# A change to a kernel

A Trainium2 kernel in raw Bass. Each change is traced through the code before it is run; then its result is given, and at the end why.

## The inputs

From the reference program:

~~~python
kernel_name = 'mk_cond_seq_d2_seqx_r8_be7c54'
~~~

The reference program's inputs, by name, type and shape:

~~~text
x: float32 [4, 256, 128]
cond_1024: float32 [4, 128]
L0_cond_norm1_w: float32 [128]
L0_cond_film1_w: float32 [128, 256]
L0_cond_film1_b: float32 [256]
L0_cond_q_w: float32 [128, 128]
L0_cond_q_b: float32 [128]
L0_cond_k_w: float32 [128, 128]
L0_cond_k_b: float32 [128]
L0_cond_v_w: float32 [128, 128]
L0_cond_v_b: float32 [128]
L0_cond_proj_w: float32 [128, 128]
L0_cond_proj_b: float32 [128]
L0_cond_norm2_w: float32 [128]
L0_cond_film2_w: float32 [128, 256]
L0_cond_film2_b: float32 [256]
L0_cond_mlp_w1: float32 [128, 512]
L0_cond_mlp_b1: float32 [512]
L0_cond_mlp_w2: float32 [512, 128]
L0_cond_mlp_b2: float32 [128]
L1_cond_W_ada: float32 [128, 128]
L1_cond_b_ada: float32 [128]
L1_cond_ln1_g: float32 [128]
L1_cond_ln1_b: float32 [128]
L1_cond_Wqkv: float32 [3072, 128]
L1_cond_qn_g: float32 [64]
L1_cond_qn_b: float32 [64]
L1_cond_kn_g: float32 [64]
L1_cond_kn_b: float32 [64]
L1_cond_Wout: float32 [128, 1024]
L1_cond_mlp_g: float32 [128]
L1_cond_mlp_b: float32 [128]
L1_cond_Wgate: float32 [8, 128]
L1_cond_fc1s: float32 [8, 512, 128]
L1_cond_b1s: float32 [8, 512]
L1_cond_fc2s: float32 [8, 128, 512]
L1_cond_b2s: float32 [8, 128]
~~~

## The kernel

This version passes the check below. Parts that the changes do not touch are left out, as marked.

~~~python
import concourse.bass as bass
from concourse import mybir
from contextlib import ExitStack
B, N, D = 4, 256, 128
TOK = B * N
P = 128
NT = TOK // P
TB = N // P
FF = 4 * D
FC = FF // P
H, HD = 16, 64
NP = H // 2
UP = 2 * B
E, DD = 8, 512
EC = DD // P
CAP = TOK // E
GR = P // E
VD = HD + 1
EPS0, EPS1 = 1e-6, 1e-5
SCALE0 = float(D) ** -0.5
COLS = {}
for _name, _n in (("norm1_w", 1), ("film1_b", 2), ("q_b", 1), ("k_b", 1), ("v_b", 1), ("norm2_w", 1),
                  ("film2_b", 2), ("mlp_b1", FC), ("b_ada", 1), ("ln1_g", 1), ("ln1_b", 1), ("qn_g", 1),
                  ("qn_b", 1), ("kn_g", 1), ("kn_b", 1), ("mlp_g", 1), ("mlp_b", 1), ("b1s", E * EC)):
    COLS[_name] = sum(n for _, n in COLS.values()), _n
NCOL = sum(n for _, n in COLS.values())
SHIFTS = [28] + list(range(24, -1, -4))
NR = len(SHIFTS)
CONST32 = {"ident": (0, P), "iota": (P, P), "step": (2 * P, NR)}
NCONST = 2 * P + NR
STAGES = 30
MEAN_WAVE, CENTRE_WAVE, HIGH_WAVE, LOW_WAVE = 9, 10, 18, 22
WAVES = STAGES + (1 + UP) // 2 + 1
NORM_SLOTS = [(2 * b + 2, 1, b) for b in range(B)]
SUM_SLOTS = [(2 * b + 3, 1, b) for b in range(B)]
TURN_SLOTS = [(2 * b + 5, 1, b) for b in range(B - 1)] + [(3, 0, B - 1)]
WOUT_PARTS = {3: [(0, 0), (0, 1)], 9: [(1, 5), (1, 6)], **{s: [(1, s - 4), (0, s - 2)] for s in range(4, 9)}}
HALVES = ((0, 0), (0, 1), (1, 0))
def in_range(p, dp):
    return not isinstance(p, int) or 0 <= p + dp < NP
def has_unit(p, s):
    return not isinstance(p, int) or 0 <= UP * p + s < UP * NP
def qkv_bank(p, t):
    return 3 if isinstance(p, int) and p == 0 and t % 2 == 0 else 4
def wait(eng, semaphore, value):
    if not isinstance(value, int) or value > 0:
        eng.wait_ge(semaphore, value)
def run_layers(eng, stages, once, slot_):
    for w in range(WAVES):
        for k, work in reversed(stages):
            if 0 <= w - k < B:
                work(w - k)
        if w in once:
            once[w]()
        for s in range(2, 2 + UP):
            if w == STAGES + (s - 1) // 2:
                slot_(-1, s)
    with eng.Fori(0, NP - 2) as p:
        for s in range(2, 2 + UP):
            slot_(p, s)
    for p in range(NP - 2, NP):
        for s in range(2, 2 + UP):
            slot_(p, s)
def conditioned_sequence_kernel(nc, x, cols, cond, film1_w, film2_w, wqkvp0, w_ada, mlp_w1, mlp_w2, rows,
                                wqkv, wout, wgate, fc1, fc2, b2s, const32, consti, constm, out):
    f32, bf16, f16, i32 = mybir.dt.float32, mybir.dt.bfloat16, mybir.dt.float16, mybir.dt.int32
    ALU, ACT, AX = mybir.AluOpType, mybir.ActivationFunctionType, mybir.AxisListType
    ds = bass.ds
    ctx = ExitStack()
    with ctx:
        def sb(name, shape, dt=f32):
            return ctx.enter_context(nc.sbuf_tensor(name, shape, dt))
        def sem(name):
            return ctx.enter_context(nc.semaphore(name))
        PS = ctx.enter_context(nc.psum_tensor("banks", [P, 8, 512], f32))
# ... lines 76 to 97 left out
        ident = c32[:, 0:P]
        mhalf = sb("mhalf", [P, 2 * 4])
        def col(name, i=0):
            o = COLS[name][0] + i
            return cols_sb[:, o:o + 1]
# ... lines 103 to 132 left out
        OH = reuse_b[:, :].bitcast(bf16).rearrange("p (t e c) -> p t e c", t=NT, e=E)
        def part(i):
            return reuse_c[:, i * TOK:(i + 1) * TOK]
        def rows_of(ap):
            return ap.rearrange("p (t d) -> p t d", d=D)
# ... lines 138 to 146 left out
        qk_raw = sb("qk_raw", [P, NT, 2 * P])
        qk_sq = sb("qk_sq", [P, TB, 2 * P])
        qk_ss = sb("qk_ss", [P, 8])
        qk_var = sb("qk_var", [P, 8])
        qk_rs = sb("qk_rs", [P, 8])
# ... lines 152 to 191 left out
        mhalf_rdy, xpb_rdy, x1b_rdy, ones_rdy, wsum_rdy, wc_rdy, w16_rdy, h16_rdy = (
            sem(n) for n in ("mhalf_rdy", "xpb_rdy", "x1b_rdy", "ones_rdy", "wsum_rdy", "wc_rdy", "w16_rdy",
                             "h16_rdy"))
        ph_rdy, v_copied = sem("ph_rdy"), sem("v_copied")
# ... lines 196 to 202 left out
        qkv_mm, qkv_copied, sq_rdy, qkss_rdy, var_rdy, rs1_rdy, qkn_rdy, qkt_mm, qk_rdy = (
            sem(n) for n in ("qkv_mm", "qkv_copied", "sq_rdy", "qkss_rdy", "var_rdy", "rs1_rdy", "qkn_rdy",
                             "qkt_mm", "qk_rdy"))
# ... lines 206 to 220 left out
        def tiles(t, b):
            return t[:, b * TB:(b + 1) * TB, :]
# ... lines 223 to 226 left out
        def _(sp):
            xv = x.rearrange("(t p) d -> p t d", p=P)
            for b in range(B):
                sp.dma_start(tiles(x0, b), tiles(xv, b)).then_inc(x_in[b], 16)
            sp.dma_start(w0[:, :, :], wqkvp0).then_inc(l0_in, 16)
            sp.dma_start(rows_sb[:, :, :], rows).then_inc(l0_in, 16)
            sp.dma_start(w1_sb[:, :], mlp_w1).then_inc(mlp_in, 16)
            sp.dma_start(w2_sb[:, :, :], mlp_w2).then_inc(mlp_in, 16)
            sp.dma_start(wqkv_sb[:, :, :, :], wqkv).then_inc(qkvw_in, 16)
            sp.dma_start(wout_sb[:, :, :], wout).then_inc(out_in, 16)
            sp.dma_start(wgate_sb[:, :], wgate).then_inc(out_in, 16)
            sp.dma_start(ci[:, :], consti).then_inc(out_in, 16)
            sp.dma_start(cm[:, :, :], constm).then_inc(out_in, 16)
            sp.dma_start(b2_sb[:, :, :], b2s).then_inc(fc_in, 16)
            sp.dma_start(fc2_sb[:, :, :, :], fc2).then_inc(fc_in, 16)
            sp.wait_ge(w16_rdy, 2)
            sp.dma_start(fc1_sb[:, :, :], fc1).then_inc(fc_in, 16)
            ov = out.rearrange("(t p) d -> p t d", p=P)
            for i in range(2):
                sp.wait_ge(out_rdy, i + 1)
                sp.dma_start(ov[:, 4 * i:4 * i + 4, :], y_out[:, 4 * i:4 * i + 4, :]).then_inc(out_st, 16)
            sp.wait_ge(out_st, 32)
        @block.gpsimd
        def _(pool):
            steps = [0]
            def rstd(dst, tmp, src, scale, eps, done):
                n = src.shape[1]
                nc.gpsimd.tensor_scalar(tmp, src, scale, eps, ALU.mult, ALU.add).then_inc(pool_step, 1)
                steps[0] += 1
                pool.wait_ge(pool_step, steps[0])
                nc.gpsimd.tensor_tensor(dst, tmp, mhalf[:, 0:n], ALU.pow).then_inc(done, 1)
            nc.gpsimd.memset(mhalf[:, :], -0.5).then_inc(mhalf_rdy, 1)
            nc.gpsimd.memset(vv[:, 0, :, :, HD:VD], 1.0).then_inc(ones_rdy, 1)
            nc.gpsimd.memset(vv[:, 1, :, :, HD:VD], 0.0).then_inc(ones_rdy, 1)
            nc.gpsimd.memset(zero[:, :], 0.0).then_inc(ones_rdy, 1)
            pool.wait_ge(mhalf_rdy, 1)
            def norm0(b):
                pool.wait_ge(ss_rdy[0], b + 1)
                sl = slice(b * TB, (b + 1) * TB)
                rstd(rs[0][:, sl], var[0][:, sl], ss[0][:, sl], 1.0 / D, EPS0, rs_rdy[0])
            def add_proj_b(b):
                pool.wait_ge(l0_in, 32)
                pool.wait_ge(x_in[b], 16)
                nc.gpsimd.tensor_tensor(tiles(xpb, b), tiles(x0, b),
                                        rows_sb[:, 0:1, :].broadcast_to([P, TB, D]), ALU.add).then_inc(xpb_rdy, 1)
            def centre_weights():
                pool.wait_ge(wsum_rdy, 1)
                nc.gpsimd.tensor_tensor(wqkv_sb[:, :, 0:2, :].rearrange("p a g (h c) -> p a (g h) c", c=HD),
                                        wqkv_sb[:, :, 0:2, :].rearrange("p a g (h c) -> p a (g h) c", c=HD),
                                        wmean[:, :, :].unsqueeze(3).broadcast_to([P, NP, 4, HD]),
                                        ALU.add).then_inc(wc_rdy, 1)
            def norm1(b):
                sl = slice(b * TB, (b + 1) * TB)
                pool.wait_ge(ss_rdy[1], b + 1)
                rstd(rs[1][:, sl], var[1][:, sl], ss[1][:, sl], 1.0 / D, EPS0, rs_rdy[1])
            def add_mlp_b2(b):
                pool.wait_ge(x1_rdy, b + 1)
                nc.gpsimd.tensor_tensor(tiles(x1b, b), tiles(x1, b),
                                        rows_sb[:, 1:2, :].broadcast_to([P, TB, D]), ALU.add).then_inc(x1b_rdy, 1)
            def norm2(b):
                sl = slice(b * TB, (b + 1) * TB)
                pool.wait_ge(ss_rdy[2], b + 1)
                rstd(rs[2][:, sl], var[2][:, sl], mv[:, 0, sl, 1], 1.0, EPS1, rs_rdy[2])
            def slot_(p, s):
                for s0, dp, b in NORM_SLOTS:
                    if s != s0 or not in_range(p, dp):
                        continue
                    g = 4 * p + 4 * dp + b
                    raw = qk_raw[:, b * TB:(b + 1) * TB, :]
                    first = isinstance(p, int) and p < 0
                    if not first:
                        pool.wait_ge(qkv_copied, 2 * g + 2)
                        nc.gpsimd.tensor_tensor(qk_sq[:, :, :], raw, raw, ALU.mult).then_inc(sq_rdy, 1)
                    pool.wait_ge(var_rdy, g + 1)
                    nc.gpsimd.tensor_tensor(qk_rs[:, :], qk_var[:, :], mhalf[:, :], ALU.pow).then_inc(rs1_rdy, 1)
                    if first:
                        continue
                    pool.wait_ge(rs1_rdy, g + 1)
                    nc.gpsimd.tensor_tensor(
                        raw.rearrange("p t (h c) -> p (t h) c", c=HD),
                        raw.rearrange("p t (h c) -> p (t h) c", c=HD),
                        qk_rs[:, :].unsqueeze(2).broadcast_to([P, 4 * TB, HD]), ALU.mult).then_inc(qkn_rdy, 1)
            run_layers(pool, ((1, norm0), (5, add_proj_b), (17, norm1), (20, add_mlp_b2), (25, norm2)),
                       {CENTRE_WAVE: centre_weights}, slot_)
            pool.wait_ge(ss_rdy[3], 1)
            rstd(rs[3][:, :], var[3][:, :], mv[:, 1, :, 1], 1.0, EPS1, rs_rdy[3])
            pool.wait_ge(xn3_rdy, 1)
            nc.gpsimd.tensor_copy(xh[:, 0, :, :], xn[1][:, :, :]).then_inc(xh_rdy, 1)
            pool.wait_ge(xh_rdy, 1)
            nc.gpsimd.tensor_tensor(xh[:, 1, :, :], xn[1][:, :, :], xh[:, 0, :, :],
                                    ALU.subtract).then_inc(xh_rdy, 1)
        def wout_product(pe, mm, i, a):
            for t in range(4 * i, 4 * i + 4):
                pe.wait_ge(ot_rdy, 4 * a + t // TB + 1)
                last = mm(PS[:, 4 + i, (t % 4) * P:(t % 4 + 1) * P], oT[:, a, t * P:(t + 1) * P],
                          wout_sb[:, a, :], start=(a == 0 and t % 4 == 0), stop=(a == NP - 1),
                          skip_group_check=True)
            return last
        def experts_pe(pe, mm, tr):
            for i in range(2):
                wout_product(pe, mm, i, NP - 1).then_inc(wo_mm, 1)
            for i in range(2):
# ... lines 329 to 357 left out
            for t in range(NT):
                pe.wait_ge(oh_rdy, t + 1)
                for i in range(2):
                    for j in range(2):
                        last = mm(PS[:, i, :], xh[:, j, t, :], OH[:, t, 4 * i:4 * i + 4, :],
                                  start=(t == 0 and j == 0), stop=(t == NT - 1 and j == 1))
                    if t == NT - 1:
                        last.then_inc(gath_mm, 1)
# ... lines 366 to 411 left out
        def _(pe):
# ... lines 413 to 421 left out
            def transposes(i, src, bank0, b):
                pe.wait_ge(xn_rdy[i], b + 1)
                for t in range(TB):
                    last = tr(PS[:, bank0 + b, t * P:(t + 1) * P], src[:, b * TB + t, :], ident)
                last.then_inc(t_done[i], 1)
            def ada():
                pe.wait_ge(silu_rdy, 1)
                pe.wait_ge(film_rdy, 1)
                mm(PS[:, 7, 0:B], wada_sb[:, :], silu[:, 3, :], start=True, stop=True).then_inc(ada_mm, 1)
            def qkv0(b):
                pe.wait_ge(l0_in, 32)
                pe.wait_ge(h_rdy[0], b + 1)
                if b == B - 1:
                    pe.wait_ge(film_rdy, 2)
                h = hT[0][:, b * N:(b + 1) * N]
                mm(PS[:, 4 + b, 0:N], w0[:, 0, :], h, start=True, stop=True)
                mm(PS[:, 4 + b, N:2 * N], w0[:, 1, :], h, start=True, stop=True)
                for t in range(TB):
                    last = mm(PS[:, b, t * P:(t + 1) * P], h[:, t * P:(t + 1) * P], w0[:, 2, :],
                              start=True, stop=True)
                last.then_inc(qkv0_mm, 1)
            def scores0(b):
                pe.wait_ge(qk0_rdy, b + 1)
                for t in range(TB):
                    last = mm(PS[:, 4 + b, t * N:(t + 1) * N], qT0[:, b * N + t * P:b * N + (t + 1) * P],
                              kT0[:, b * N:(b + 1) * N], start=True, stop=True)
                last.then_inc(s0_mm, 1)
            def turn_probs0(b):
                pe.wait_ge(pn0_rdy, b + 1)
                pe.wait_ge(v0_rdy, b + 1)
                for m in range(TB):
                    for t in range(TB):
                        last = tr(PS[:, b, m * N + t * P:m * N + (t + 1) * P], pn0[:, b, t, m * P:(m + 1) * P],
                                  ident)
                last.then_inc(pt0_mm, 1)
            def values0(b):
                pe.wait_ge(pt0_rdy, b + 1)
                for m in range(TB):
                    last = mm(PS[:, 4 + b, 0:N], v0[:, b * TB + m, :], pT0[:, b, m, :],
                              start=(m == 0), stop=(m == TB - 1))
                last.then_inc(o0_mm, 1)
            def project0(b):
                pe.wait_ge(o0_rdy, b + 1)
                for t in range(TB):
                    last = mm(PS[:, b, t * P:(t + 1) * P], oT0[:, b * N + t * P:b * N + (t + 1) * P], w0[:, 3, :],
                              start=True, stop=True)
                last.then_inc(proj_mm, 1)
            def mlp_up(b):
                pe.wait_ge(mlp_in, 32)
                pe.wait_ge(h_rdy[1], b + 1)
                for c in range(FC):
                    last = mm(PS[:, b + 4 * (c // 2), (c % 2) * N:(c % 2 + 1) * N], w1_sb[:, c * P:(c + 1) * P],
                              hT[1][:, b * N:(b + 1) * N], start=True, stop=True)
                    if c % 2:
                        last.then_inc(up_mm, 1)
            def mlp_down(b):
                pe.wait_ge(gel_rdy, b + 1)
                for t in range(TB):
                    for c in range(FC):
                        last = mm(PS[:, b, t * P:(t + 1) * P],
                                  gel[:, c, b * N + t * P:b * N + (t + 1) * P], w2_sb[:, c, :],
                                  start=(c == 0), stop=(c == FC - 1))
                last.then_inc(down_mm, 1)
            def scores(p, s, b, hh):
                u = UP * p + s
                pe.wait_ge(qk_rdy, 4 * (p + s // UP) + b + 1)
                wait(pe, exp_rdy, u - 1)
                hs = slice(hh * HD, (hh + 1) * HD)
                for t in range(TB):
                    last = mm(PS[:, s % 2, t * N:(t + 1) * N], qT[hs, b, t * P:(t + 1) * P], kT[hs, b, :],
                              start=True, stop=True)
                last.then_inc(s_mm, 1)
            def one(p):
                return slice(p, p + 1) if isinstance(p, int) else ds(p, 1)
            def make_qkv(p, t):
                g = NT * p + t
                nt, np_ = (t + 1) % NT, p + (t + 1) // NT
                first = isinstance(p, int) and p <= 0
                if first:
                    wait(pe, v_copied, g - 1)
                    if g >= 1:
                        pe.wait_ge(qkv_copied, g)
                    if np_ == 0:
                        pe.wait_ge(h16_rdy, 2 * (nt // TB) + 2)
                else:
                    wait(pe, v_copied, g)
                bank = qkv_bank(p, t)
                if in_range(np_, 0):
                    for n, (i, j) in enumerate(HALVES):
                        last = mm(PS[:, bank, 0:2 * P], h16[:, i, nt * P:(nt + 1) * P],
                                  wqkv16[:, j, one(np_), 0:2 * P], start=(n == 0), stop=(n == 2))
                if in_range(p, 0):
                    for n, (i, j) in enumerate(HALVES):
                        last = mm(PS[:, bank, 2 * P:3 * P], h16[:, i, t * P:(t + 1) * P],
                                  wqkv16[:, j, one(p), 2 * P:3 * P], start=(n == 0), stop=(n == 2))
                last.then_inc(qkv_mm, 1)
            def turn_probs(p, s):
                u = UP * p + s
                pe.wait_ge(exp_rdy, u + 1)
                wait(pe, pt_rdy, u - 1)
                for m in range(TB):
                    for t in range(TB):
                        last = tr(PS[:, 2 + s % 2, m * N + t * P:m * N + (t + 1) * P],
                                  pr[:, s % 2, t, m * P:(m + 1) * P], ident)
                last.then_inc(pt_mm, 1)
            def turn_qk(p, b):
                g = 4 * p + b
                pe.wait_ge(qkn_rdy, g + 1)
                wait(pe, qk_rdy, g)
                for i in range(2):
                    for t in range(TB):
                        last = tr(PS[:, 5, i * N + t * P:i * N + (t + 1) * P], qk_raw[:, b * TB + t, i * P:(i + 1) * P],
                                  ident)
                last.then_inc(qkt_mm, 1)
            def values(p, s):
                u, b, hh = UP * p + s, (s % UP) // 2, s % 2
                pe.wait_ge(pt_rdy, u + 1)
                wait(pe, o_rdy, u)
                for t in range(TB):
                    for m in range(TB):
                        for n, (i, j) in enumerate(HALVES):
                            last = mm(PS[:, 6, t * VD:(t + 1) * VD], pT[:, s % 2, i, m, t * P:(t + 1) * P],
                                      vv[:, j, b * TB + m, hh, :], start=(m == 0 and n == 0),
                                      stop=(m == TB - 1 and n == 2))
                last.then_inc(pv_mm, 1)
            def turn_out(p, b):
                g = 4 * p + b
                pe.wait_ge(o_rdy, 2 * g + 2)
                if isinstance(p, int):
                    wait(pe, ot_rdy, g)
                for t in range(TB):
                    last = tr(PS[:, 7, t * P:(t + 1) * P], on[:, b * TB + t, :], ident)
                last.then_inc(ot_mm, 1)
            def first_qk():
                pe.wait_ge(w16_rdy, 2)
                pe.wait_ge(x2_rdy, B)
                make_qkv(-1, NT - 1)
            def slot_(p, s):
                if has_unit(p, s + 1):
                    scores(p, s + 1, (s + 1) % UP // 2, (s + 1) % 2)
                if has_unit(p, s):
                    if isinstance(p, int) and p < 0:
                        pe.wait_ge(ones_rdy, 3)
                        if s == 1 + UP:
                            pe.wait_ge(v_copied, NT - 1)
                    turn_probs(p, s)
                for s0, dp, b in TURN_SLOTS:
                    if s == s0 and in_range(p, dp):
                        turn_qk(p + dp, b)
                if s in (3, 5, 7, 9) and in_range(p, 0):
                    turn_out(p, (s - 3) // 2)
                if has_unit(p, s - 1):
                    values(p, s - 1)
                if in_range(p, 1):
                    make_qkv(p + 1, s - 2)
                elif s > 2:
                    pe.wait_ge(out_in, 64)
                    pe.wait_ge(v_copied, NT * NP)
                    if s > 3:
                        pe.wait_ge(qk_rdy, 4 * NP)
                    for i, a in WOUT_PARTS[s]:
                        wout_product(pe, mm, i, a)
            run_layers(pe, ((3, lambda b: transposes(0, xn[0], 0, b)), (5, qkv0), (7, scores0), (11, turn_probs0),
                            (13, values0), (15, project0), (19, lambda b: transposes(1, xn[1], 4, b)),
                            (21, mlp_up), (23, mlp_down), (27, lambda b: transposes(2, xn[0], 4, b))),
                       {4: ada, STAGES - 1: first_qk}, slot_)
            experts_pe(pe, mm, tr)
        @block.scalar
        def _(act):
            av = nc.scalar.activation
            act.dma_start(cols_sb[:, :], cols).then_inc(film_in, 16)
            act.dma_start(cond_sb[:, :], cond).then_inc(film_in, 16)
            act.dma_start(film_w[0][:, :], film1_w).then_inc(film_in, 16)
            act.dma_start(film_w[1][:, :], film2_w).then_inc(film_in, 16)
            act.dma_start(c32[:, :], const32).then_inc(const_in, 16)
            act.dma_start(wada_sb[:, :], w_ada).then_inc(const_in, 16)
            act.wait_ge(film_in, 64)
            av(silu[:, 0, :], cond_sb[:, :], ACT.Exp, scale=-1.0).then_inc(silu_exp, 1)
            def turned(i, bank0, scale, bias, b):
                act.wait_ge(t_done[i], b + 1)
                av(hT[i][:, b * N:(b + 1) * N], PS[:, bank0 + b, 0:N], ACT.Identity, scale=scale,
                   bias=bias).then_inc(h_rdy[i], 1)
            def film0(b):
                act.wait_ge(film_rdy, 1)
                turned(0, 0, fA[0][:, b:b + 1], fB[0][:, b:b + 1], b)
            def film1(b):
                turned(1, 4, fA[1][:, b:b + 1], fB[1][:, b:b + 1], b)
            def affine1(b):
                act.wait_ge(film_rdy, 3)
                turned(2, 4, col("ln1_g"), fB[2][:, b:b + 1], b)
            def bias_qk0(b):
                act.wait_ge(qkv0_mm, b + 1)
                av(qT0[:, b * N:(b + 1) * N], PS[:, 4 + b, 0:N], ACT.Identity, scale=SCALE0, bias=qbs[:, :])
                av(kT0[:, b * N:(b + 1) * N], PS[:, 4 + b, N:2 * N], ACT.Identity,
                   bias=col("k_b")).then_inc(qk0_rdy, 1)
            def exps0(b):
                act.wait_ge(nm0_rdy, b + 1)
                for t in range(TB):
                    last = av(p0[:, b, t, :], PS[:, 4 + b, t * N:(t + 1) * N], ACT.Exp, bias=nm0[:, b, t:t + 1],
                              accum_out=sum0[:, b, t:t + 1])
                last.then_inc(exp0_rdy, 1)
            def bias_v0(b):
                act.wait_ge(o0_mm, b + 1)
                av(oT0[:, b * N:(b + 1) * N], PS[:, 4 + b, 0:N], ACT.Identity, bias=col("v_b")).then_inc(o0_rdy, 1)
            def high_weights():
                act.wait_ge(wc_rdy, 1)
                av(w_half[0], w_all, ACT.Copy).then_inc(w16_rdy, 1)
            def gelu0(b):
                for c in range(FC):
                    if c % 2 == 0:
                        act.wait_ge(up_mm, 2 * b + c // 2 + 1)
                    last = av(gel[:, c, b * N:(b + 1) * N], PS[:, b + 4 * (c // 2), (c % 2) * N:(c % 2 + 1) * N],
                              ACT.Gelu, bias=col("mlp_b1", c))
                last.then_inc(gel_rdy, 1)
            def copy_qkv(p, t):
                g = NT * p + t
                act.wait_ge(qkv_mm, g + 2)
                nt, np_ = (t + 1) % NT, p + (t + 1) // NT
                bank = qkv_bank(p, t)
                if in_range(np_, 0):
                    last = av(qk_raw[:, nt, :], PS[:, bank, 0:2 * P], ACT.Copy)
                if not in_range(p, 0):
                    last.then_inc(qkv_copied, 1)
                    return
                av(vv[:, 0, t, :, 0:HD], PS[:, bank, 2 * P:3 * P].rearrange("p (h c) -> p h c", c=HD),
                   ACT.Copy).then_inc(qkv_copied, 1)
            def exps(p, s):
                u = UP * p + s
                act.wait_ge(nm_rdy, u + 1)
                wait(act, pt_mm, u - 1)
                for t in range(TB):
                    last = av(pr[:, s % 2, t, :], PS[:, s % 2, t * N:(t + 1) * N], ACT.Exp,
                              bias=nm[:, s % 2, t:t + 1])
                last.then_inc(exp_rdy, 1)
            def norm_qk(p, b):
                g = 4 * p + b
                act.wait_ge(qkt_mm, g + 1)
                av(qT[:, b, :], PS[:, 5, 0:N], ACT.Identity, scale=qg8[:, 0:1], bias=qg8[:, 1:2])
                av(kT[:, b, :], PS[:, 5, N:2 * N], ACT.Identity, scale=col("kn_g"),
                   bias=col("kn_b")).then_inc(qk_rdy, 1)
            def copy_out(p, b):
                g = 4 * p + b
                act.wait_ge(ot_mm, g + 1)
                pp = slice(p, p + 1) if isinstance(p, int) else ds(p, 1)
                av(oT[:, pp, b * N:(b + 1) * N], PS[:, 7, 0:N], ACT.Copy).then_inc(ot_rdy, 1)
            def copy_high(p, s):
                u = UP * p + s
                act.wait_ge(pt_mm, u + 1)
                wait(act, pv_mm, u - 1)
                av(pT[:, s % 2, 0, :, :], PS[:, 2 + s % 2, :].rearrange("p (m n) -> p m n", n=N),
                   ACT.Copy).then_inc(ph_rdy, 1)
            def slot_(p, s):
                if has_unit(p, s):
                    copy_high(p, s)
                if has_unit(p, s + 1):
                    exps(p, s + 1)
                if in_range(p, 1):
                    copy_qkv(p + 1, s - 2)
                for s0, dp, b in TURN_SLOTS:
                    if s == s0 and in_range(p, dp):
                        norm_qk(p + dp, b)
                if s in (3, 5, 7, 9) and in_range(p, 0):
                    copy_out(p, (s - 3) // 2)
            run_layers(act, ((4, film0), (6, bias_qk0), (9, exps0), (14, bias_v0), (20, film1), (22, gelu0),
                             (28, affine1)),
                       {HIGH_WAVE: high_weights, STAGES - 1: lambda: copy_qkv(-1, NT - 1)}, slot_)
            for i in range(2):
                act.wait_ge(x3t_mm, i + 1)
                av(x3T[:, 512 * i:512 * (i + 1)], PS[:, 2 + i, :], ACT.Copy).then_inc(x3t_rdy, 1)
            act.wait_ge(lsub_rdy, 1)
            av(lexp[:, :, :], lsub[:, :, :], ACT.Exp).then_inc(lexp_rdy, 1)
            for i in range(2):
                act.wait_ge(gt_mm, i + 1)
                av(V[:, 512 * i:512 * (i + 1)], PS[:, 5 + i, :], ACT.Copy).then_inc(v_rdy, 1)
            act.wait_ge(nmr_rdy, 1)
            for t in range(NT):
                last = av(xn[1][:, t, :], x3[:, t, :], ACT.Identity, scale=rs[3][:, t:t + 1], bias=nmr[:, t:t + 1])
            last.then_inc(xn3_rdy, 1)
            def copy_slots(t):
                act.wait_ge(oht_mm, t + 1)
                av(ohT[:, :, t * P:(t + 1) * P], PS[:, 2 + t % 4, :].bitcast(bf16).rearrange(
                    "p (e n) -> p e n", e=E), ACT.Copy).then_inc(oht_rdy, 1)
            for t in range(NT - 1):
                copy_slots(t)
            for i in range(2):
                act.wait_ge(gath_mm, i + 1)
                av(gT[:, 4 * i:4 * i + 4, :], PS[:, i, :].rearrange("p (e c) -> p e c", c=CAP), ACT.Identity,
                   scale=col("mlp_g"), bias=col("mlp_b")).then_inc(g_rdy, 1)
            copy_slots(NT - 1)
            for e in range(E):
# ... lines 712 to 714 left out
                for c in range(EC):
                    last = av(hid[:, e % 2, c, :], PS[:, e % 2, c * CAP:(c + 1) * CAP], ACT.Gelu_apprx_tanh,
                              bias=col("b1s", e * EC + c))
                last.then_inc(hid_rdy, 1)
        @block.vector
        def _(dve):
            ts, tt, stt = nc.vector.tensor_scalar, nc.vector.tensor_tensor, nc.vector.scalar_tensor_tensor
            red, cp = nc.vector.tensor_reduce, nc.vector.tensor_copy
            steps = [0]
            def link(ins):
                ins.then_inc(dve_step, 1)
                steps[0] += 1
                dve.wait_ge(dve_step, steps[0])
            def row_stats(i, src, n):
                link(nc.vector.bn_stats(stats[:, i, n, :], src[:, n, :]))
                return nc.vector.bn_aggr(mv[:, i, n, :], stats[:, i, n, :])
            def squares(i, src, b):
                for t in range(TB):
                    n = b * TB + t
                    if n >= 2 or i:
                        dve.wait_ge(dve_step, steps[0])
                    last = nc.vector.tensor_tensor_reduce(out=sq[:, t, :], in0=src[:, n, :], in1=src[:, n, :],
                                                          scale=1.0, scalar=0.0, op0=ALU.mult, op1=ALU.add,
                                                          accum_out=ss[i][:, n:n + 1])
                last.then_inc(ss_rdy[i], 1)
            def scaled(i, src, dst, b):
                dve.wait_ge(rs_rdy[i], b + 1)
                for t in range(TB):
                    n = b * TB + t
                    last = ts(dst[:, n, :], src[:, n, :], rs[i][:, n:n + 1], None, ALU.mult)
                last.then_inc(xn_rdy[i], 1)
            def squares0(b):
                dve.wait_ge(x_in[b], 16)
                if b:
                    dve.wait_ge(ss_rdy[0], b)
                squares(0, x0, b)
            def film():
                dve.wait_ge(silu_exp, 1)
                link(ts(silu[:, 1, :], silu[:, 0, :], 1.0, None, ALU.add))
                link(nc.vector.reciprocal(silu[:, 2, :], silu[:, 1, :]))
                tt(silu[:, 3, :], cond_sb[:, :], silu[:, 2, :], ALU.mult).then_inc(silu_rdy, 1)
                ts(film1c[:, 0:1], col("film1_b", 0), 1.0, None, ALU.add)
                ts(film1c[:, 1:2], col("film2_b", 0), 1.0, None, ALU.add)
# ... lines 758 to 764 left out
                last.then_inc(film_rdy, 1)
            def shift1():
                dve.wait_ge(ada_mm, 1)
                ts(fB[2][:, :], PS[:, 7, 0:B], col("b_ada"), col("ln1_b"), ALU.add, ALU.add).then_inc(film_rdy, 1)
                ts(qg8[:, 0:1], col("qn_g"), HD ** -0.5, None, ALU.mult)
                ts(qg8[:, 1:2], col("qn_b"), HD ** -0.5, None, ALU.mult).then_inc(film_rdy, 1)
            def copy_v0(b):
                dve.wait_ge(qkv0_mm, b + 1)
                cp(tiles(v0, b), PS[:, b, 0:N].rearrange("p (t d) -> p t d", d=D)).then_inc(v0_rdy, 1)
            def row_max0(b):
                dve.wait_ge(s0_mm, b + 1)
                red(nm0[:, b, :], PS[:, 4 + b, :].rearrange("p (t m) -> p t m", m=N), AX.X, ALU.max,
                    negate=True).then_inc(nm0_rdy, 1)
            def normalize0(b):
                dve.wait_ge(exp0_rdy, b + 1)
                link(nc.vector.reciprocal(rec0[:, b, :], sum0[:, b, :]))
                for t in range(TB):
                    last = ts(pn0[:, b, t, :], p0[:, b, t, :], rec0[:, b, t:t + 1], None, ALU.mult)
                last.then_inc(pn0_rdy, 1)
            def copy_probs0(b):
                dve.wait_ge(pt0_mm, b + 1)
                cp(pT0[:, b, :, :], PS[:, b, :].rearrange("p (t m) -> p t m", m=N)).then_inc(pt0_rdy, 1)
            def mean_weights():
                dve.wait_ge(qkvw_in, 16)
                link(red(wsum[:, :, :], wqkv_sb[:, :, 0:2, :].rearrange("p a g (h c) -> p a (g h) c", c=HD), AX.X,
                         ALU.add))
                ts(wmean[:, :, :], wsum[:, :, :], -1.0 / HD, None, ALU.mult).then_inc(wsum_rdy, 1)
            def low_weights():
                dve.wait_ge(w16_rdy, 1)
                tt(w_half[1], w_all, w_half[0], ALU.subtract).then_inc(w16_rdy, 1)
            def residual1(b):
                dve.wait_ge(proj_mm, b + 1)
                dve.wait_ge(xpb_rdy, b + 1)
                tt(tiles(x1, b), PS[:, b, 0:N].rearrange("p (t d) -> p t d", d=D), tiles(xpb, b),
                   ALU.add).then_inc(x1_rdy, 1)
                dve.wait_ge(x1_rdy, b + 1)
                if b:
                    dve.wait_ge(ss_rdy[1], b)
                else:
                    dve.wait_ge(ss_rdy[0], B)
                squares(1, x1, b)
            def residual2(b):
                dve.wait_ge(down_mm, b + 1)
                dve.wait_ge(x1b_rdy, b + 1)
                tt(tiles(x2, b), PS[:, b, 0:N].rearrange("p (t d) -> p t d", d=D), tiles(x1b, b),
                   ALU.add).then_inc(x2_rdy, 1)
                dve.wait_ge(x2_rdy, b + 1)
                for t in range(TB):
                    last = row_stats(0, x2, b * TB + t)
                last.then_inc(ss_rdy[2], 1)
            def normed2(b):
                dve.wait_ge(rs_rdy[2], b + 1)
                dve.wait_ge(t_done[0], b + 1)
                for t in range(TB):
                    n = b * TB + t
                    last = ts(xn[0][:, n, :], x2[:, n, :], mv[:, 0, n, 0:1], rs[2][:, n:n + 1], ALU.subtract,
                              ALU.mult)
                last.then_inc(xn_rdy[2], 1)
            def halve_input(b):
                dve.wait_ge(h_rdy[2], b + 1)
                h = hT[2][:, b * N:(b + 1) * N]
                cp(h16[:, 0, b * N:(b + 1) * N], h).then_inc(h16_rdy, 1)
                dve.wait_ge(h16_rdy, 2 * b + 1)
                tt(h16[:, 1, b * N:(b + 1) * N], h, h16[:, 0, b * N:(b + 1) * N], ALU.subtract).then_inc(h16_rdy, 1)
            def row_max(p, s):
                u = UP * p + s
                dve.wait_ge(s_mm, u + 1)
                wait(dve, exp_rdy, u - 1)
                red(nm[:, s % 2, :], PS[:, s % 2, :].rearrange("p (t m) -> p t m", m=N), AX.X, ALU.max,
                    negate=True).then_inc(nm_rdy, 1)
            def copy_low(p, s):
                u = UP * p + s
                dve.wait_ge(ph_rdy, u + 1)
                tt(pT[:, s % 2, 1, :, :], PS[:, 2 + s % 2, :].rearrange("p (m n) -> p m n", n=N),
                   pT[:, s % 2, 0, :, :], ALU.subtract).then_inc(pt_rdy, 1)
            def copy_v_low(p, t):
                g = NT * p + t
                dve.wait_ge(qkv_copied, g + 2)
                tt(vv[:, 1, t, :, 0:HD], PS[:, qkv_bank(p, t), 2 * P:3 * P].rearrange("p (h c) -> p h c", c=HD),
                   vv[:, 0, t, :, 0:HD], ALU.subtract).then_inc(v_copied, 1)
            def scale_qk(b):
                dve.wait_ge(rs1_rdy, b + 1)
                raw = qk_raw[:, b * TB:(b + 1) * TB, :].rearrange("p t (h c) -> p (t h) c", c=HD)
                tt(raw, raw, qk_rs[:, :].unsqueeze(2).broadcast_to([P, 4 * TB, HD]), ALU.mult).then_inc(qkn_rdy, 1)
            def sum_squares(p, b, first):
                g = 4 * p + b
                raw = qk_raw[:, b * TB:(b + 1) * TB, :]
                if first:
                    dve.wait_ge(qkv_copied, 2 * g + 2)
                    wait(dve, var_rdy, g)
                    tt(qk_sq[:, :, :], raw, raw, ALU.mult).then_inc(sq_rdy, 1)
                dve.wait_ge(sq_rdy, g + 1)
                red(qk_ss[:, :], qk_sq[:, :, :].rearrange("p t (h c) -> p (t h) c", c=HD), AX.X,
                    ALU.add).then_inc(qkss_rdy, 1)
                dve.wait_ge(qkss_rdy, g + 1)
                wait(dve, rs1_rdy, g)
                ts(qk_var[:, :], qk_ss[:, :], 1.0 / HD, EPS1, ALU.mult, ALU.add).then_inc(var_rdy, 1)
            def normalize(p, s):
                u, b, hh = UP * p + s, (s % UP) // 2, s % 2
                dve.wait_ge(pv_mm, u + 1)
                o = PS[:, 6, 0:TB * VD].rearrange("p (t c) -> p t c", c=VD)
                nc.vector.reciprocal(rec[:, s % 2, :], o[:, :, HD]).then_inc(rec_rdy, 1)
                dve.wait_ge(rec_rdy, u + 1)
                tt(on[:, b * TB:(b + 1) * TB, hh * HD:(hh + 1) * HD], o[:, :, 0:HD],
                   rec[:, s % 2, :].unsqueeze(2).broadcast_to([P, TB, HD]), ALU.mult).then_inc(o_rdy, 1)
            def slot_(p, s):
                if has_unit(p, s + 1):
                    row_max(p, s + 1)
                first = isinstance(p, int) and p < 0
                for s0, dp, b in SUM_SLOTS:
                    if s == s0 and in_range(p, dp):
                        if first and b:
                            scale_qk(b - 1)
                        sum_squares(p + dp, b, first)
                if has_unit(p, s - 1):
                    normalize(p, s - 1)
                if has_unit(p, s):
                    copy_low(p, s)
                if in_range(p, 1):
                    copy_v_low(p + 1, s - 2)
                if first and s == 1 + UP:
                    scale_qk(B - 1)
            run_layers(dve, ((0, squares0), (2, lambda b: scaled(0, x0, xn[0], b)), (6, copy_v0), (8, row_max0),
                             (10, normalize0), (12, copy_probs0), (16, residual1),
                             (18, lambda b: scaled(1, x1, xn[1], b)), (24, residual2), (26, normed2),
                             (29, halve_input)),
                       {3: film, 5: shift1, MEAN_WAVE: mean_weights, LOW_WAVE: low_weights}, slot_)
            for i in range(2):
                dve.wait_ge(wo_mm, i + 1)
                tt(x3[:, 4 * i:4 * i + 4, :], PS[:, 4 + i, :].rearrange("p (t d) -> p t d", d=D),
                   x2[:, 4 * i:4 * i + 4, :], ALU.add).then_inc(x3_rdy, 1)
            dve.wait_ge(x3_rdy, 2)
            for t in range(NT):
                last = row_stats(1, x3, t)
            last.then_inc(ss_rdy[3], 1)
            dve.wait_ge(lg_mm, 1)
            lg = PS[:, 0, 0:NT * E].rearrange("p (t e) -> p t e", e=E)
            link(red(lmax[:, :], lg, AX.X, ALU.max))
            tt(lsub[:, :, :], lg, lmax[:, :].unsqueeze(2).broadcast_to([P, NT, E]), ALU.subtract).then_inc(lsub_rdy, 1)
            dve.wait_ge(lexp_rdy, 1)
            link(red(lsum[:, :], lexp[:, :, :], AX.X, ALU.add))
            link(nc.vector.reciprocal(lrec[:, :], lsum[:, :]))
            link(tt(gate[:, :, :].rearrange("p e t -> p t e"), lexp[:, :, :],
                    lrec[:, :].unsqueeze(2).broadcast_to([P, NT, E]), ALU.mult))
            cp(gx[:, :, :, :], gate[:, :, :].rearrange("p e t -> p t e").unsqueeze(3).broadcast_to([P, NT, E, GR]))\
                .then_inc(gx_rdy, 1)
            cp(gx2[:, :, :, :], gate[:, :, :].unsqueeze(3).broadcast_to([P, E, NT, 2])).then_inc(gx_rdy, 1)
            cp(g3[:, :, :, 0], gate[:, :, :]).then_inc(g3_rdy, 1)
            dve.wait_ge(g3_rdy, 1)
            link(tt(gr[:, 0, :, :], gate[:, :, :], g3[:, :, :, 0], ALU.subtract))
            cp(g3[:, :, :, 1], gr[:, 0, :, :]).then_inc(g3_rdy, 1)
            dve.wait_ge(g3_rdy, 2)
            link(tt(gr[:, 1, :, :], gr[:, 0, :, :], g3[:, :, :, 1], ALU.subtract))
            cp(g3[:, :, :, 2], gr[:, 1, :, :]).then_inc(g3_rdy, 1)
            cp(iotab[:, :], c32[:, P:2 * P]).then_inc(constb_rdy, 1)
# ... lines 920 to 922 left out
            dve.wait_ge(rs_rdy[3], 1)
            stt(nmr[:, :], mv[:, 1, :, 0], -1.0, rs[3][:, :], ALU.mult, ALU.mult).then_inc(nmr_rdy, 1)
            dve.wait_ge(gt_mm, 3)
            link(cp(V2[:, :], PS[:, 7, 0:P]))
# ... lines 927 to 930 left out
            with dve.Fori(0, NR) as r:
# ... lines 932 to 935 left out
                ts(okb[:, :], cnt[:, 0:1], float(CAP), None, ALU.is_ge).then_inc(ok_rdy, 1)
                tt(prefix[:, :], prefix[:, :], digit[:, :], ALU.bitwise_or).then_inc(prefix_rdy, 1)
                dve.wait_ge(prefix_rdy, r + 1)
                tt(trial[:, :], prefix[:, :], ci[:, ds(r + 1, 1)], ALU.bitwise_or).then_inc(trial_rdy, 1)
                dve.wait_ge(k_mm, r + 1)
                ts(digit[:, :], PS[:, 4, 0:1], -1.0, c32[:, ds(r + 2 * P, 1)], ALU.add, ALU.mult)\
                    .then_inc(dig_rdy, 1)
                dve.wait_ge(dig_rdy, r + 1)
                dve.wait_ge(trial_rdy, r + 1)
                tt(thr[:, :], trial[:, :], digit[:, :], ALU.bitwise_or).then_inc(thr_rdy, 1)
            dve.wait_ge(thr_rdy, NR + 1)
            kth = thr[:, :].bitcast(f32)
# ... lines 948 to 957 left out
            dve.wait_ge(off_mm, 1)
            stt(slot[:, :], scan2[:, :], PS[:, 6, 0:1], mask[:, :], ALU.add, ALU.mult).then_inc(slot_rdy, 1)
            dve.wait_ge(slot_mm, 1)
            link(cp(slotT[:, :, :, :], PS[:, 7, 0:P].rearrange("p (e t j) -> p e t j", t=NT, j=2)))
# ... lines 962 to 969 left out
            tt(b2_sb[:, :, :], b2_sb[:, :, :], wsel[:, :].unsqueeze(2).broadcast_to([P, E, D]),
               ALU.mult).then_inc(b2w_rdy, 1)
            dve.wait_ge(b2w_rdy, 1)
            for f in range(E):
# ... lines 974 to 980 left out
                link(cp(y2[:, f % 2, 0, :], y))
                tt(y2[:, f % 2, 1, :], y, y2[:, f % 2, 0, :], ALU.subtract).then_inc(y_rdy, 1)
            for i in range(2):
                dve.wait_ge(sum_mm, i + 1)
                tt(y_out[:, 4 * i:4 * i + 4, :], PS[:, 6 + i, :].rearrange("p (t d) -> p t d", d=D),
                   x3[:, 4 * i:4 * i + 4, :], ALU.add).then_inc(out_rdy, 1)
def kernel(**inputs):
# ... lines 988 to 995 left out
    for n in ("qn_g", "qn_b", "kn_g", "kn_b"):
        columns[n] = np.tile(g1(n), 2)
# ... lines 998 to 1004 left out
    tile_of, first = part % GR // 2, (part % 2 == 0)[:, None]
# ... lines 1006 to 1020 left out
    args = [nc.dram_tensor(k, v.shape, mybir.dt.from_np(v.dtype), kind="ExternalInput").ap()
            for k, v in arrays.items()]
    args.append(nc.dram_tensor("out_0", (TOK, D), mybir.dt.float32, kind="ExternalOutput").ap())
# ... lines 1024 to 1027 left out
~~~

## The check

Each version is built for the chip and then run in the instruction-level simulator with its race detector on. The run must end, and the outputs must be finite and agree with the reference within bounds. A version can fail by a data race, a semaphore race, a deadlock, NaN or inf, wrong values, a read of memory that it has not written, or a refusal by the build. The simulator fills memory that was never written with NaN and refuses most reads of bytes that still belong to an earlier tile.

## Change 1, to the kernel above

~~~diff
--- before.py
+++ after.py
@@ -30,7 +30,7 @@
 NCONST = 2 * P + NR
 STAGES = 30
 MEAN_WAVE, CENTRE_WAVE, HIGH_WAVE, LOW_WAVE = 9, 10, 18, 22
-WAVES = STAGES + (1 + UP) // 2 + 1
+WAVES = STAGES + UP
 NORM_SLOTS = [(2 * b + 2, 1, b) for b in range(B)]
 SUM_SLOTS = [(2 * b + 3, 1, b) for b in range(B)]
 TURN_SLOTS = [(2 * b + 5, 1, b) for b in range(B - 1)] + [(3, 0, B - 1)]
@@ -45,16 +45,15 @@
 def wait(eng, semaphore, value):
     if not isinstance(value, int) or value > 0:
         eng.wait_ge(semaphore, value)
-def run_layers(eng, stages, once, slot_):
+def run_layers(eng, stages, once, first_slot, slot_):
     for w in range(WAVES):
         for k, work in reversed(stages):
             if 0 <= w - k < B:
                 work(w - k)
         if w in once:
             once[w]()
-        for s in range(2, 2 + UP):
-            if w == STAGES + (s - 1) // 2:
-                slot_(-1, s)
+        if w >= STAGES:
+            first_slot(w - STAGES + 2)
     with eng.Fori(0, NP - 2) as p:
         for s in range(2, 2 + UP):
             slot_(p, s)
@@ -287,27 +286,30 @@
                 sl = slice(b * TB, (b + 1) * TB)
                 pool.wait_ge(ss_rdy[2], b + 1)
                 rstd(rs[2][:, sl], var[2][:, sl], mv[:, 0, sl, 1], 1.0, EPS1, rs_rdy[2])
+            def first_slot(s):
+                b = s - 2
+                if b < B:
+                    pool.wait_ge(var_rdy, b + 1)
+                    if b:
+                        pool.wait_ge(qkn_rdy, b)
+                    nc.gpsimd.tensor_tensor(qk_rs[:, :], qk_var[:, :], mhalf[:, :], ALU.pow).then_inc(rs1_rdy, 1)
             def slot_(p, s):
                 for s0, dp, b in NORM_SLOTS:
                     if s != s0 or not in_range(p, dp):
                         continue
                     g = 4 * p + 4 * dp + b
                     raw = qk_raw[:, b * TB:(b + 1) * TB, :]
-                    first = isinstance(p, int) and p < 0
-                    if not first:
-                        pool.wait_ge(qkv_copied, 2 * g + 2)
-                        nc.gpsimd.tensor_tensor(qk_sq[:, :, :], raw, raw, ALU.mult).then_inc(sq_rdy, 1)
+                    pool.wait_ge(qkv_copied, 2 * g + 2)
+                    nc.gpsimd.tensor_tensor(qk_sq[:, :, :], raw, raw, ALU.mult).then_inc(sq_rdy, 1)
                     pool.wait_ge(var_rdy, g + 1)
                     nc.gpsimd.tensor_tensor(qk_rs[:, :], qk_var[:, :], mhalf[:, :], ALU.pow).then_inc(rs1_rdy, 1)
-                    if first:
-                        continue
                     pool.wait_ge(rs1_rdy, g + 1)
                     nc.gpsimd.tensor_tensor(
                         raw.rearrange("p t (h c) -> p (t h) c", c=HD),
                         raw.rearrange("p t (h c) -> p (t h) c", c=HD),
                         qk_rs[:, :].unsqueeze(2).broadcast_to([P, 4 * TB, HD]), ALU.mult).then_inc(qkn_rdy, 1)
             run_layers(pool, ((1, norm0), (5, add_proj_b), (17, norm1), (20, add_mlp_b2), (25, norm2)),
-                       {CENTRE_WAVE: centre_weights}, slot_)
+                       {CENTRE_WAVE: centre_weights}, first_slot, slot_)
             pool.wait_ge(ss_rdy[3], 1)
             rstd(rs[3][:, :], var[3][:, :], mv[:, 1, :, 1], 1.0, EPS1, rs_rdy[3])
             pool.wait_ge(xn3_rdy, 1)
@@ -556,14 +558,27 @@
                 pe.wait_ge(w16_rdy, 2)
                 pe.wait_ge(x2_rdy, B)
                 make_qkv(-1, NT - 1)
+            def first_slot(s):
+                b = s - 2
+                if b < B:
+                    make_qkv(0, TB * b)
+                    make_qkv(0, TB * b + 1)
+                if s >= UP - 1:
+                    scores(-1, s + 1, (s + 1) % UP // 2, (s + 1) % 2)
+                if s >= UP:
+                    if s == UP:
+                        pe.wait_ge(ones_rdy, 3)
+                    else:
+                        pe.wait_ge(v_copied, NT - 1)
+                    turn_probs(-1, s)
+                if 0 <= b - 3 < B - 1:
+                    turn_qk(0, b - 3)
+                if s > UP:
+                    values(-1, s - 1)
             def slot_(p, s):
                 if has_unit(p, s + 1):
                     scores(p, s + 1, (s + 1) % UP // 2, (s + 1) % 2)
                 if has_unit(p, s):
-                    if isinstance(p, int) and p < 0:
-                        pe.wait_ge(ones_rdy, 3)
-                        if s == 1 + UP:
-                            pe.wait_ge(v_copied, NT - 1)
                     turn_probs(p, s)
                 for s0, dp, b in TURN_SLOTS:
                     if s == s0 and in_range(p, dp):
@@ -584,7 +599,7 @@
             run_layers(pe, ((3, lambda b: transposes(0, xn[0], 0, b)), (5, qkv0), (7, scores0), (11, turn_probs0),
                             (13, values0), (15, project0), (19, lambda b: transposes(1, xn[1], 4, b)),
                             (21, mlp_up), (23, mlp_down), (27, lambda b: transposes(2, xn[0], 4, b))),
-                       {4: ada, STAGES - 1: first_qk}, slot_)
+                       {4: ada, STAGES - 1: first_qk}, first_slot, slot_)
             experts_pe(pe, mm, tr)
         @block.scalar
         def _(act):
@@ -682,9 +697,25 @@
                         norm_qk(p + dp, b)
                 if s in (3, 5, 7, 9) and in_range(p, 0):
                     copy_out(p, (s - 3) // 2)
+            def first_slot(s):
+                b = s - 2
+                if b < B:
+                    copy_qkv(0, TB * b)
+                    act.wait_ge(qkv_copied, 2 * b + 2)
+                    if b:
+                        act.wait_ge(var_rdy, b)
+                    raw = qk_raw[:, b * TB:(b + 1) * TB, :]
+                    av(qk_sq[:, :, :], raw, ACT.Square).then_inc(sq_rdy, 1)
+                    copy_qkv(0, TB * b + 1)
+                if s >= UP:
+                    copy_high(-1, s)
+                if s >= UP - 1:
+                    exps(-1, s + 1)
+                if 0 <= b - 3 < B - 1:
+                    norm_qk(0, b - 3)
             run_layers(act, ((4, film0), (6, bias_qk0), (9, exps0), (14, bias_v0), (20, film1), (22, gelu0),
                              (28, affine1)),
-                       {HIGH_WAVE: high_weights, STAGES - 1: lambda: copy_qkv(-1, NT - 1)}, slot_)
+                       {HIGH_WAVE: high_weights, STAGES - 1: lambda: copy_qkv(-1, NT - 1)}, first_slot, slot_)
             for i in range(2):
                 act.wait_ge(x3t_mm, i + 1)
                 av(x3T[:, 512 * i:512 * (i + 1)], PS[:, 2 + i, :], ACT.Copy).then_inc(x3t_rdy, 1)
@@ -846,13 +877,8 @@
                 dve.wait_ge(rs1_rdy, b + 1)
                 raw = qk_raw[:, b * TB:(b + 1) * TB, :].rearrange("p t (h c) -> p (t h) c", c=HD)
                 tt(raw, raw, qk_rs[:, :].unsqueeze(2).broadcast_to([P, 4 * TB, HD]), ALU.mult).then_inc(qkn_rdy, 1)
-            def sum_squares(p, b, first):
+            def sum_squares(p, b):
                 g = 4 * p + b
-                raw = qk_raw[:, b * TB:(b + 1) * TB, :]
-                if first:
-                    dve.wait_ge(qkv_copied, 2 * g + 2)
-                    wait(dve, var_rdy, g)
-                    tt(qk_sq[:, :, :], raw, raw, ALU.mult).then_inc(sq_rdy, 1)
                 dve.wait_ge(sq_rdy, g + 1)
                 red(qk_ss[:, :], qk_sq[:, :, :].rearrange("p t (h c) -> p (t h) c", c=HD), AX.X,
                     ALU.add).then_inc(qkss_rdy, 1)
@@ -867,28 +893,37 @@
                 dve.wait_ge(rec_rdy, u + 1)
                 tt(on[:, b * TB:(b + 1) * TB, hh * HD:(hh + 1) * HD], o[:, :, 0:HD],
                    rec[:, s % 2, :].unsqueeze(2).broadcast_to([P, TB, HD]), ALU.mult).then_inc(o_rdy, 1)
+            def first_slot(s):
+                b = s - 2
+                if b < B:
+                    copy_v_low(0, TB * b)
+                    sum_squares(0, b)
+                    copy_v_low(0, TB * b + 1)
+                if 0 < b <= B:
+                    scale_qk(b - 1)
+                if s >= UP - 1:
+                    row_max(-1, s + 1)
+                if s > UP:
+                    normalize(-1, s - 1)
+                if s >= UP:
+                    copy_low(-1, s)
             def slot_(p, s):
                 if has_unit(p, s + 1):
                     row_max(p, s + 1)
-                first = isinstance(p, int) and p < 0
                 for s0, dp, b in SUM_SLOTS:
                     if s == s0 and in_range(p, dp):
-                        if first and b:
-                            scale_qk(b - 1)
-                        sum_squares(p + dp, b, first)
+                        sum_squares(p + dp, b)
                 if has_unit(p, s - 1):
                     normalize(p, s - 1)
                 if has_unit(p, s):
                     copy_low(p, s)
                 if in_range(p, 1):
                     copy_v_low(p + 1, s - 2)
-                if first and s == 1 + UP:
-                    scale_qk(B - 1)
             run_layers(dve, ((0, squares0), (2, lambda b: scaled(0, x0, xn[0], b)), (6, copy_v0), (8, row_max0),
                              (10, normalize0), (12, copy_probs0), (16, residual1),
                              (18, lambda b: scaled(1, x1, xn[1], b)), (24, residual2), (26, normed2),
                              (29, halve_input)),
-                       {3: film, 5: shift1, MEAN_WAVE: mean_weights, LOW_WAVE: low_weights}, slot_)
+                       {3: film, 5: shift1, MEAN_WAVE: mean_weights, LOW_WAVE: low_weights}, first_slot, slot_)
             for i in range(2):
                 dve.wait_ge(wo_mm, i + 1)
                 tt(x3[:, 4 * i:4 * i + 4, :], PS[:, 4 + i, :].rearrange("p (t d) -> p t d", d=D),
~~~

### Trace

1. Hunks in the diff's order.
- `WAVES` goes from 30 + 4 + 1 = 35 to 38. `run_layers` takes `first_slot` and calls `first_slot(w - STAGES + 2)`, so s = 2..9 at waves 30..37.
- Pool: the p = -1 branch of `slot_` becomes `first_slot`, which does the `pow` into `qk_rs`, waiting on `var_rdy` and on `qkn_rdy`. `slot_` loses `first`.
- PE: `first_slot` issues two `make_qkv` per step for b = 0..3 (banks 3 and 4), `turn_qk(0, b - 3)` (bank 5), and `scores`, `turn_probs` and `values` for p = -1 (banks 0 to 3 and 6).
- ACT: `first_slot` issues two `copy_qkv`, a `Square` into `qk_sq` with `sq_rdy`, `copy_high`, `exps` and `norm_qk(0, b - 3)`.
- DVE: `sum_squares` drops its own squaring along with the waits on `qkv_copied` and `var_rdy`. `first_slot` holds two `copy_v_low`, `sum_squares`, `scale_qk`, and the attention parts.

2. Waves. The last layer stage is k = 29 with b = 3, at w = 32. Layer work still overlaps s = 2..4, as it did before. `transposes(2, .., 3)` sits at PE wave 30, `affine1(3)` at ACT wave 31, and `halve_input(3)` at DVE wave 32.

3. Does PE deadlock on `h16_rdy`? `make_qkv(0,1)` has nt = 2 and waits for 4, met by `halve_input(1)` at DVE wave 30, ahead of that wave's slot. `make_qkv(0,3)` waits for 6, from `halve_input(2)` at DVE wave 31. It needs `affine1(2)` at ACT wave 30, before that wave's slot. `make_qkv(0,5)` waits for 8, from DVE wave 32, fed by ACT wave 31. All of these precede the consumer slots, so there is no cycle here.

4. Are banks 3 and 4 reused safely? `make_qkv(0,0)` writes bank 3, last read by `residual2(3)`, and `first_qk` waited `pe.wait_ge(x2_rdy, B)`. `make_qkv(0,1)` writes bank 4 after `qkv_copied` >= 1, the copy of step -1. `make_qkv(0,2)` (g = 2) waits for `v_copied` >= 1 and `qkv_copied` >= 2, so both readers of bank 3 from g = 0 have finished. `make_qkv(0,7)` waits for `v_copied` >= 6 and `qkv_copied` >= 7, which means counts through t = 5, the previous user of bank 4. This closes.

5. Squares on ACT. At b = 0, `copy_qkv(0,0)` brings `qkv_copied` to 2, and `act.wait_ge(qkv_copied, 2 * b + 2)` is met once tiles 0 and 1 are in `qk_raw`. At b = 1 the same wait asks for 4: tiles 2 and 3. Overwriting `qk_sq` waits for `var_rdy` >= b, and that increment follows the reduction that read `qk_sq`. ScalarE reading and writing SBUF is legal. The removed DVE waits therefore have their counterparts on ACT.

6. Is `sq_rdy` a semaphore race, now that ACT raises it 1..4 and Pool from 5? Pool first raises it after `qkv_copied` >= 10 and after its own `first_slot(5)` waited `var_rdy` >= 4, which depends on `sq_rdy` = 4. Ordered.

7. `qk_rs` and `qk_var`. Pool at b = 1 waits `qkn_rdy` >= 1, so DVE's `scale_qk(0)` has read `qk_rs`. DVE at b = 1 waits for `rs1_rdy` >= 1 before rewriting `qk_var`. `scale_qk(0)` follows `sum_squares(0,1)` in s = 3, and that one needs only `rs1_rdy` 1. At s = 6, `scale_qk(3)` waits for `rs1_rdy` 4, which Pool gives after `qkn_rdy` 3. No cycle, no overlap.

8. `qk_raw` is a single buffer of NT = 8 tiles. Which copies write pair 1 into it? In `copy_qkv`, `nt, np_ = (t + 1) % NT, p + (t + 1) // NT`. With p = 0 and t = 7, nt = 0 and np_ = 1, `in_range(1, 0)` holds, and `av(qk_raw[:, nt, :], ...)` writes tile 0 with pair 1's data. Who still needs tile 0 of pair 0? `turn_qk(0, 0)`, which transposes `qk_raw[:, b * TB + t, ...]` for tiles 0 and 1.

9. Before the change, `copy_qkv(0,7)` came at s = 9, and `norm_qk(0,0)` at s = 5 on the same ACT queue waited `qkt_mm` >= 1 earlier, which ordered the transposes before the overwrite. Now, at s = 5, b = 3:
- PE: `make_qkv(0, 6)`, `make_qkv(0, 7)`, then `turn_qk(0, 0)`, since b - 3 = 0.
- ACT: `copy_qkv(0, 6)`, `Square`, `copy_qkv(0, 7)`, then `norm_qk(0, 0)`.

10. Does any wait order the transposes of tile 0 before ACT's copy? `copy_qkv(0,7)` waits `act.wait_ge(qkv_mm, g + 2)` = 9, raised by `make_qkv(0,7)`, which PE issues before `turn_qk(0,0)`. The other ACT waits so far in s = 5 are `qkv_mm` >= 8, `qkv_copied` >= 8 and `var_rdy` >= 3. None depends on `qkt_mm`. The first `qkt_mm` wait is in `norm_qk(0,0)`, after the copy.

11. Does any wait order them the other way? `turn_qk(0,0)` waits `qkn_rdy` >= 1, raised by `scale_qk(0)` in s = 3, and `wait(pe, qk_rdy, 0)` emits nothing. So PE's read of `qk_raw[:, 0, :]` and ACT's write of it have no ordering in either direction. The Trainium skill's overview says that engines run in parallel and synchronise only through semaphores, and none stands here. If ACT won, unscaled pair 1 data would replace pair 0's.

12. Remaining places. `turn_qk(0,1)` and `(0,2)` read tiles 2..5, rewritten only in the next slots after their `norm_qk`. `scores(-1, 8)` at s = 7 waits `qk_rdy` >= 1, from ACT s = 5. `scores(-1, 10)` waits `qk_rdy` >= 2, from ACT s = 6. `turn_probs(-1, 9)` keeps `v_copied` >= 7, and bank 3 is then free because the last use of it, t = 6, has been read. `exps` and `copy_high` swap nothing between engines that their semaphores do not cover.

13. Weighing. The build and the earlier slots show no obstacle, no deadlock is met before s = 5, and omitted lines do not alter the quoted order. The first fault is the unordered pair in s = 5: the ACT write of `qk_raw[:, 0, :]` against the PE transposes of the same tile. It exists on every schedule, so a data race report is expected, with wrong values only as a possible consequence.

Verdict before the run: it fails with a data race (chance of passing: 4 in 100).

### Result

The version failed with a data race.

~~~text
RaceCondition: Single-core race (core 0)
WRITE(qk_raw) without proper synchronization with prior op READ(qk_raw) which is PE instruction #185, but this WRITE is only synchronized with PE instructions through #184.
Prior Instruction I-520 :  PE Matmult wait:S[qkn_rdy]>=1 out=[dt.float32@banks_set+2560:[[4096, 128], [1, 128]]] in=[dt.float32@c32_set:[[264, 128], [1, 128]], dt.float32@qk_raw_set:[[2048, 128], [1, 128]]] start_tensor_calc=True stop_tensor_calc=True is_transpose=True tile_size=(128, 128) tile_position=(0, 0) 
Current Instruction I-2164 : ACT Activation wait:S[qkv_mm]>=9 out=[dt.float32@qk_raw_set:[[2048, 128], [1, 256]]] in=[dt.float32@banks_set+2048:[[4096, 128], [1, 256]], 0, 1, 0] func=ActivationFunctionType.Copy 
~~~

## Trying a fix

Steps 8 to 11 found this fault. The WRITE waiting `qkv_mm>=9` is `copy_qkv(0,7)`; PE instruction #185, waiting `qkn_rdy>=1`, belongs to `turn_qk(0, 0)`. The wait covers PE only through #184. ACT must wait for `qkt_mm` 1 before that copy.

~~~diff
--- before.py
+++ after.py
@@ -707,4 +707,6 @@
                     raw = qk_raw[:, b * TB:(b + 1) * TB, :]
                     av(qk_sq[:, :, :], raw, ACT.Square).then_inc(sq_rdy, 1)
+                    if b == B - 1:
+                        act.wait_ge(qkt_mm, 1)
                     copy_qkv(0, TB * b + 1)
                 if s >= UP:
~~~

The count 1 is raised by the last transpose of `turn_qk(0, 0)`, so the copy into tile 0 follows all four reads. The new risk is deadlock: PE issues `make_qkv(0, 7)` and then the transposes without needing that copy, and `scale_qk(0)` belongs to s = 3, so no cycle closes. Tiles 1 to 7 are rewritten only after their `norm_qk`. A second fault hidden by this early stop remains possible but unlikely. Chance of passing: 93 in 100.

The patched version passed the check.

The pass confirms the cause and that the added wait closes no cycle; the patched version was not run on a chip. The patch cures the fault: tile 0 is overwritten only after the transposes that read it. It gives up one overlap, since ACT's last copy of the prologue, its value half included, can no longer run beside `turn_qk(0, 0)`. The moved slots stay, and the printed code shows no other place to mend.

## Why change 1 failed

The deciding rule is in the Trainium skill, "Trainium Architecture — The Big Picture": engines run in parallel and synchronise only through semaphores. Before the change the copy into tile 0 came at s = 9, behind `norm_qk(0, 0)` on the ACT queue, whose wait on the transposes protected the tile. A chip could transpose pair 1's unscaled data as pair 0's (not run).

The trace in hindsight. The trace's forecast of a data race was right. Steps 8 to 11 hold and decided it. Step 2's "as it did before" is incomplete: `w == STAGES + (s - 1) // 2` also put s = 5 and 6 in wave 32, so the old overlap was s = 2..6 and the new one is shorter. The verdict does not rest on this. The pass of the patched version agrees with step 3's finding of no cycle and step 7's ordering of `qk_rs`, as far as the simulator checks. Step 13's remark that omitted lines do not alter the order cannot be checked in the printed code.

To carry over. When a software-pipelined step that writes ahead into a single buffer is moved to an earlier slot, compute the wrapped index that each moved trip writes, and check that a chain of waits, direct or through another engine, still orders the last read of that place before the write.
